# A change to a kernel

A Trainium2 kernel in raw Bass. Each change is traced through the code before it is run; then its result is given, and at the end why.

## The inputs

From the reference program:

~~~python
kernel_name = 'mk_cond_seq_d2_seqx_r4_29cc88'
~~~

The reference program's inputs, by name, type and shape:

~~~text
x: float32 [2, 1024, 288]
cond_1152: float32 [2, 288]
L0_cond_P: float32 [288, 64]
L0_cond_W: float32 [2016, 288]
L0_cond_b: float32 [2016]
L1_cond_qkv_w: float32 [288, 864]
L1_cond_qkv_b: float32 [864]
L1_cond_proj_w: float32 [288, 288]
L1_cond_proj_b: float32 [288]
L1_cond_fc1_w: float32 [288, 1152]
L1_cond_fc1_b: float32 [1152]
L1_cond_fc2_w: float32 [1152, 288]
L1_cond_fc2_b: float32 [288]
L1_cond_ada_w: float32 [288, 1728]
L1_cond_ada_b: float32 [1728]
~~~

## The kernel

This version passes the check below. Parts that the changes do not touch are left out, as marked.

~~~python
from contextlib import ExitStack
import concourse.bass as bass
from concourse import mybir
F32 = mybir.dt.float32
F16 = mybir.dt.float16
ALU = mybir.AluOpType
ACT = mybir.ActivationFunctionType
AX = mybir.AxisListType
B, T, D = 2, 1024, 288
R = 64
H, DH = 16, 18
MLP = 4 * D
P = 128
NT = B * T // P
CH = 512
# ... lines 16 to 19 left out
NSKEW = R * (R - 1) // 2
# ... lines 21 to 25 left out
def build(nc, x, c, pmat, wskew, bskew, qkv_w, qkv_b, proj_w, proj_b, fc1_w, fc1_b, fc2_w, fc2_b, ada_w, ada_b, out):
    with ExitStack() as ctx:
        def sb(name, shape, dt=F32):
            return ctx.enter_context(nc.sbuf_tensor(name, shape, dt))
        def sem(name):
            return ctx.enter_context(nc.semaphore(name))
        psum = ctx.enter_context(nc.psum_tensor("psum", [P, 8, 512], F32))
        bank = [psum[:, i, :] for i in range(8)]
        X = sb("X", [P, NT, D])
        big = sb("big", [P, 22528])
# ... lines 36 to 48 left out
        GATE0 = big[:, 12288:12288 + B * D].rearrange("p (b n) -> p b n", b=B)
        JUNK = big[0:WROWS, o:o + 4 * D].rearrange("p (a n) -> p a n", a=4)
        o += 6 * D
        assert o <= 22528 - 3 * B * T
        XT = big[:, 22528 - 3 * B * T:22528].rearrange("p (b t) -> p b t", b=3)
        stage = sb("stage", [P, 18 * D])
        SWQ = stage[:, 0:9 * D].rearrange("p (b n) -> p b n", b=3)
        SW2 = stage[:, 9 * D:18 * D].rearrange("p (b n) -> p b n", b=NF)
        WQ = sb("WQ", [P, 5, 3 * D], F16)
        WP = sb("WP", [P, B, 5, D], F16)
        W1 = sb("W1", [P, 5, MLP], F16)
        W2 = sb("W2", [P, 2, NF, D], F16)
        GATE = sb("GATE", [P, B, D])
        MOD = sb("MOD", [P, 4, 3, B])
# ... lines 63 to 68 stand in the diff
            n = 1
            for d in dims:
                n *= d
            a = scratch[0:rows, used[0]:used[0] + n]
            used[0] += n
# ... lines 74 to 78 left out
        VR = part(WROWS, 2, B, WTILES)
# ... lines 80 to 82 left out
        lowrow = sb("lowrow", [P, 1])
        primed = sb("primed", [P, 1])
# ... lines 85 to 88 left out
        CT = part(P, 3, B)
        SC = part(P, 3, 3, B)
# ... lines 91 to 99 left out
        UP = part(R, B, R)
        NEGI = part(P, R)
        XX = part(P, 2 * R)
        YY = part(P, 2, 2 * R)
# ... lines 104 to 107 left out
        GATEB = scratch[0:1, o:o + 2 * D].rearrange("p (g n) -> p g n", g=2)
        SC32 = scratch[:, o + 2 * D:o + 2 * D + 96].rearrange("p (b n) -> p b n", b=3)
        ST = sb("ST", [P, 2, 8, NT])
        MV = sb("MV", [P, 2, NT, 2])
        BN = sb("BN", [P, 2, 6])
        SELV = sb("SELV", [P, DH], F16)
        ident16 = sb("ident16", [P, P], F16)
        MX = sb("MX", [P, NCH, 64])
        MRT = sb("MRT", [64, NCH, P], F16)
        RD = sb("RD", [P, 2, 2, 16])
        o = 0
        DX = D + 64
        XN = scratch[:, o:o + 2 * TPC * DX].rearrange("p (a t n) -> p a t n", a=2, t=TPC)
        o += 2 * TPC * DX
# ... lines 122 to 128 stand in the diff
        assert o + 8 * D <= 4 * 2112 + 2 * D
        HQ = stage[:, 0:4096].bitcast(F16).rearrange("p (a w h c) -> p a w h c", a=TPC, w=2, h=H)
        TOK = scratch[:, 9312:9320]
        QKT = [big[:, 14336:22528].bitcast(F16).rearrange("p (w c) -> p w c", w=2),
               big[:, 0:8192].bitcast(F16).rearrange("p (w c) -> p w c", w=2)]
        VT = big[:, 8192:12288].bitcast(F16)
        E = big[:, 12288:12288 + 4 * CH].rearrange("p (a c n) -> p a c n", a=2, c=2)
        AO = stage[:, 0:NT * D].rearrange("p (b a e c d) -> p b a e c d", b=B, a=8, e=2, c=8)
        GT = [big[:, 0:NF * CH].bitcast(F16).rearrange("p (s f n) -> p s f n", s=2, f=NF),
              big[:, NF * CH:2 * NF * CH].bitcast(F16).rearrange("p (s f n) -> p s f n", s=2, f=NF)]
        G32 = big[:, 2 * NF * CH:2 * NF * CH + 2 * CH].rearrange("p (a n) -> p a n", a=2)
        YT = big[:, 2 * (NF + 1) * CH:2 * (NF + 1) * CH + 6 * D].rearrange("p (a n) -> p a n", a=6)
        B2ALL = stage[:, NT * D:NT * D + D]
        GB2 = scratch[:, 8704:8704 + B * D].rearrange("p (b n) -> p b n", b=B)
        vd = nc.dram_tensor("skew_entries", [B, NSKEW], F32, kind="Internal").ap()
# ... lines 144 to 175 left out
        col_ready, col_done = sem("col_ready"), sem("col_done")
        vcol_ready, vcol_done = sem("vcol_ready"), sem("vcol_done")
        mr_psum, mr_ready = sem("mr_psum"), sem("mr_ready")
        max_in = [sem(f"max_in{i}") for i in range(NCH)]
        mx_ready, mx_used = sem("mx_ready"), sem("mx_used")
        s_ready, exp_done = sem("s_ready"), sem("exp_done")
        vg_psum, vg_ready, pv_ready, o_sum, o_norm = (sem(n) for n in ("vg_psum", "vg_ready", "pv_ready", "o_sum", "o_norm"))
# ... lines 183 to 187 left out
        vg_clear, ot_ready, o_turned = sem("vg_clear"), sem("ot_ready"), sem("o_turned")
# ... lines 189 to 201 left out
        ADA_ROWS = ((0, 1, 3, 4), (2, 5))
# ... lines 203 to 206 left out
        for n, w in enumerate(work):
            pieces += [(n, p_) for p_ in range({"P'": 6, "mod": 3}.get(w, 4 if w[0] == "a" else 6 if w[1] == 3 else 4))]
# ... lines 209 to 211 left out
        LAG = 2
        EXP_AT = 44
        piece_at, k, short, thin = [], 7, set(range(ROWS_AT, ROWS_AT + 3)), set()
        for n, w in enumerate(work):
            zt = w in ((0, 3), (1, 3))
            each = 1 if zt else A_STEP.get(w, 4)
            if zt:
                k = max(k, ZT_AT)
            mine = [k + i // each for i in range(sum(1 for m, _ in pieces if m == n))]
# ... lines 221 to 223 left out
        def skew_now(k):
            n = B * (k - 7) if k < 12 else 5 + k - 7
            return range(n, min(n + (2 if k < 12 else 1), B * WTILES)) if k >= 7 else range(0)
# ... lines 227 to 229 left out
        assert sum(len(skew_now(k)) for k in range(V_END + 1)) == B * WTILES
# ... lines 231 to 237 left out
        TRB = [bank[0], bank[1]]
# ... lines 239 to 241 left out
        MXB, VB, PO = [bank[3], bank[4]], [bank[2], bank[7]], [bank[5], bank[6]]
        SB = [[bank[0], bank[1]], MXB]
        OB = VB
        FB = [bank[2], bank[3], bank[4]]
        YB = [bank[5], bank[6]]
        PARTS = ((0, 0, P), (1, 1, P), (2, 0, P), (3, 1, P), (0, 2, P), (1, 3, P), (4, 4, 98))
# ... lines 248 to 254 stand in the diff
        HALVES = 3 * DH
        MROWS = HALVES + 8
        jobs, slots = [], {}
        for pr in range(2 * NCH):
            for k in range(12 if pr < NCH else 8):
                slots.setdefault(6 * pr + 7 + k // 2, []).append(len(jobs))
                jobs.append((pr, k // 4, k % 4))
            for n in (0, 1):
                if pr == (4, 6)[n]:
# ... lines 264 to 274 stand in the diff
        assert max(slots) < NSLOT
        def unit(gu):
# ... lines 277 to 289 stand in the diff
            for b, (r0, n) in enumerate(BLK):
                sp.dma_start(PS[0:n, b, :], pmat[r0:r0 + n, :]).then_inc(in_p, 16)
            sp.wait_ge(ct_clear, 1)
            for b, (r0, n) in enumerate(BLK):
# ... lines 294 to 296 left out
            for i in (0, 2, 1, 3):
                b, a = divmod(TPC * i, 8)
                sp.dma_start(X[:, TPC * i:TPC * i + TPC, :], x[b].rearrange("(p a) d -> p a d", a=8)[:, a:a + TPC, :]).then_inc(in_x[i], 16)
            def staged(w, bias, dst, s_):
                sp.dma_start(dst[:, 0:2, :], w[0:2 * P, :].rearrange("(b p) n -> p b n", p=P)).then_inc(s_, 16)
                for g in range(3):
                    sp.dma_start(dst[32 * g:32 * g + 32, 2, :], w[2 * P:D, :]).then_inc(s_, 16)
                for g in range(2):
                    sp.dma_start(dst[96 + g:97 + g, 2, :], bias.rearrange("(a n) -> a n", a=1)).then_inc(s_, 16)
# ... lines 306 to 317 left out
            for i in range(0, R - 1, 2):
                at, rows = i * (2 * R - 1 - i) // 2, min(2, R - 1 - i)
                src = bass.AP(tensor=vd.tensor, offset=vd.offset + at, ap=[[R - 2 - i, rows], [NSKEW, B], [1, R - 1 - i]])
                sp.dma_start(UP[i:i + rows, :, i + 1:R], src, allow_slow_non_contiguous=True).then_inc(up_in, 16)
            sp.wait_ge(weights, 5)
            src = bass.AP(tensor=fc2_b.tensor, offset=fc2_b.offset, ap=[[0, P], [1, D]])
            sp.dma_start(B2ALL, src).then_inc(in_b2, 16)
            def max_row(n):
                if n < 2:
                    sp.wait_ge(col_done, JOB[("max", n)] + 1)
                else:
                    sp.wait_ge(mr_ready, n - 1)
                for c_ in range(2):
                    at = 32 * P * (n % 2)
                    row = QKT[n // 2][R * c_ + MROWS:R * c_ + MROWS + 1, 0, at:at + 32 * P]
                    sp.dma_start(row.rearrange("p (u j) -> p u j", u=32), MRT[32 * c_:32 * c_ + 32, n, :]).then_inc(max_in[n], 16)
# ... lines 334 to 341 left out
        def _(pool):
            steps = [0]
            def chain(ins):
                steps[0] += 1
                ins.then_inc(pool_step, 1)
                pool.wait_ge(pool_step, steps[0])
            pool.memset(CT[:, :, :], 0.0).then_inc(ct_clear, 1)
            chain(pool.memset(ident[:, :], 0.0))
            chain(pool.memset(below[:, :], -1.0))
            chain(pool.memset(GA[LOWER, :], 0.0))
            chain(pool.affine_select(out=ident[:, :], in_=ident[:, :], compare_op=ALU.not_equal, fill=1.0, base=0,
                                     pattern=[[-1, P]], channel_multiplier=1))
            for g in range(2):
                half = below[R * g:R * g + R, :]
                chain(pool.affine_select(out=half, in_=half, compare_op=ALU.is_gt, fill=0.0, base=LAG * g,
                                         pattern=[[-1, R + 2]], channel_multiplier=1))
            chain(pool.memset(SC32[:, :, :], 0.0))
            chain(pool.memset(ones[:, :], 1.0))
            chain(pool.tensor_scalar(TWO, ident[0:R, 0:R], 2.0, None, ALU.mult))
            pool.tensor_copy(GA[UPPER, R:2 * R], ident[0:R, 0:R]).then_inc(consts, 1)
            pool.wait_ge(consts, 1)
            for g in range(2):
                at = slice(R * g, R * g + R)
                chain(pool.tensor_scalar(NEGI[at, :], ident[at, at], -1.0, None, ALU.mult))
            pool.memset(UP[:, :, :], 0.0).then_inc(up_clear, 1)
            for g in range(2):
# ... lines 368 to 373 stand in the diff
            chain(pool.memset(lowrow[64:P, :], -1.0))
            chain(pool.affine_select(out=lowrow[96:P, :], in_=lowrow[96:P, :], compare_op=ALU.not_equal, fill=0.0, base=0,
                                     pattern=[[0, 1]], channel_multiplier=1))
            chain(pool.tensor_copy(SELV[:, :], ident[:, 0:DH]))
            for j in (DH, R, R + DH):
                chain(pool.tensor_tensor(SELV[:, :], SELV[:, :], ident[:, j:j + DH], ALU.add))
            for src, dst, n, s_ in ((SWQ, WQ, 3 * D, in_wq), (SW1, W1, MLP, in_w1)):
                pool.wait_ge(s_, 96)
                chain(pool.tensor_scalar(src[:, 0:2, :], src[:, 0:2, :], FINE, None, ALU.mult))
                chain(pool.tensor_copy(dst[:, 0:2, :], src[:, 0:2, :]))
                pool.tensor_tensor(dst[:, 2:4, :], src[:, 0:2, :], dst[:, 0:2, :], ALU.subtract).then_inc(weights, 1)
                r = slice(0, 98)
                chain(pool.tensor_scalar(src[r, 2, :], src[r, 2, :], FINE, None, ALU.mult))
                chain(pool.tensor_copy(dst[r, 4, :], src[r, 2, :]))
                chain(pool.tensor_scalar(dst[r, 4, :], dst[r, 4, :], lowrow[r, :], None, ALU.mult))
                pool.tensor_tensor(dst[r, 4, :], src[r, 2, :], dst[r, 4, :], ALU.add).then_inc(weights, 1)
            pool.wait_ge(in_w2, 16)
            chain(pool.tensor_scalar(SW2, SW2, FINE, None, ALU.mult))
            chain(pool.tensor_copy(W2[:, 0], SW2))
            pool.tensor_tensor(W2[:, 1], SW2, W2[:, 0], ALU.subtract).then_inc(weights, 1)
            chain(pool.tensor_copy(TOK, ident[:, 0:8]))
            for j in range(1, 16):
                chain(pool.tensor_tensor(TOK, TOK, ident[:, 8 * j:8 * j + 8], ALU.add))
            for i in range(TPC):
                hot = TOK.unsqueeze(1).broadcast_to([P, H, 8])
                chain(pool.tensor_scalar(HQ[:, i, 0, :, HALVES:MROWS], hot, MASK[0], None, ALU.mult))
                chain(pool.tensor_scalar(HQ[:, i, 1, :, HALVES:MROWS], hot, -MASK[1], MASK[1], ALU.mult, ALU.add))
                chain(pool.memset(HQ[:, i, 0, :, MROWS:R], 0.0))
                chain(pool.memset(HQ[:, i, 1, :, MROWS:R], MROW))
            pool.tensor_copy(ident16[:, :], ident[:, :]).then_inc(att_const, 1)
            pool.wait_ge(att_const, 1)
            pool.wait_ge(rot_psum, 3)
            for a_ in range(2):
                pool.memset(HT[96:P, a_, 4, :], FINE).then_inc(ht_ones, 1)
                pool.wait_ge(ht_ones, a_ + 1)
            pool.wait_ge(in_wp, 96)
            pool.wait_ge(fill_done, FG + 3)
            for b in range(B):
                r = slice(0, 98)
                chain(pool.tensor_tensor(WPG[:, 0:2, :], SWP[:, 0:2, :], GATE0[:, b, :].unsqueeze(1).broadcast_to([P, 2, D]), ALU.mult))
                chain(pool.tensor_copy(WP[:, b, 0:2, :], WPG[:, 0:2, :]))
                pool.tensor_tensor(WP[:, b, 2:4, :], WPG[:, 0:2, :], WP[:, b, 0:2, :], ALU.subtract).then_inc(folded, 1)
                chain(pool.tensor_tensor(WPG[r, 2, :], SWP[r, 2, :], GATE0[r, b, :], ALU.mult))
                chain(pool.tensor_copy(WP[r, b, 4, :], WPG[r, 2, :]))
                chain(pool.tensor_scalar(WP[r, b, 4, :], WP[r, b, 4, :], lowrow[r, :], None, ALU.mult))
# ... lines 419 to 425 left out
            for t in range(NT):
                pool.wait_ge(proj_mul, t + 1)
                pool.tensor_tensor(X[:, t, :], X[:, t, :], YT[:, t % 6, :], ALU.add).then_inc(x_mid, 1)
            for t in range(NT):
                pool.wait_ge(xn_main, TPC * (NCH + t // TPC) + t % TPC + 1)
                pool.wait_ge(g_low, NF * min(t // TPC + 1, TPC - 1) + 2 * (t % TPC) + 1)
                pool.tensor_tensor(X[:, t, :], X[:, t, :], GB2[:, t // 8, :], ALU.add).then_inc(x_bias, 1)
        @block.tensor
        def _(pe):
# ... lines 435 to 445 left out
            pe.matmul(BELOW, ident[:, :], below[:, :], start=True, stop=True).then_inc(two_ready, 1)
            clock(FILL[1], XX[:, :], KEEP)
            def filler(n, p_):
# ... lines 449 to 460 left out
                elif work[n][0] == "a":
# ... lines 462 to 465 left out
                    for j, v in enumerate(ADA_ROWS[int(work[n][-1])]):
                        o_, cols = f[32 * j:32 * j + 32, 0:D], slice(D * v, D * v + D)
# ... lines 468 to 491 left out
            def gate(n):
# ... lines 493 to 496 left out
                pe.matmul(f[:, 0:D], ident[0:R, row:row + 1].broadcast_to([R, P]), AD[0:R, 1, :], start=True, stop=True).then_inc(fill_ready, 1)
# ... lines 498 to 506 left out
            def exp_step(n):
# ... lines 508 to 510 left out
                src = YY[:, n % 2, :]
                for h in range(2):
                    cols = slice(R * h, R * h + R)
# ... lines 514 to 579 left out
            for b in range(B):
                g = slice(R * b, R * b + R)
                mm = pe.matmul(ROTP[g, 0:R], T1[g, :], V2[g, :], start=True, stop=True)
            mm.then_inc(rot_psum, 1)
            clock(PIV[1], ident[:, :], 2 * P)
            pe.wait_ge(rot_sb, 2)
            for b in range(B):
                g = slice(R * b, R * b + R)
                mm = pe.matmul(PIV[0][g, 0:D], NTs[g, :], PT2[g, :], start=True, stop=True)
            mm.then_inc(rot_psum, 1)
            clock(PIV[1], ident[:, :], 2 * P)
            pe.wait_ge(rot_sb, 3)
            def delta(t):
# ... lines 593 to 596 left out
                b, a = divmod(t, 8)
                g = slice(R * b, R * b + R)
                out = XB[t] if t < TPC else FILL[t % 2]
                pe.matmul(out[:, 0:D], ZT[g, P * a:P * a + P], ROT[g, :], start=t >= TPC, stop=True).then_inc(delta_ready, 1)
            def turn(n, blocks=(0, 1, 2)):
# ... lines 602 to 604 left out
                for b in blocks:
# ... lines 606 to 612 left out
                    for j in range(TPC):
                        cols = slice(P * j, P * j + P)
                        rows = 96 if b == 2 else P
# ... lines 616 to 619 left out
                        if n < NCH:
                            mm = pe.matmul(f[0:rows, cols], XN[:, n % 2, j, r0:r0 + rows], order[:, :], start=True, stop=True)
                            continue
                        if not attended:
                            mm = pe.transpose(f[0:rows, cols], XN[:, n % 2, j, r0:r0 + rows], ident[:, :])
# ... lines 625 to 649 stand in the diff
                for hh in range(4):
                    for c_ in range(2):
                        mm = pe.matmul(out[R * c_:R * c_ + 2 * DH, P * hh:P * hh + P],
                                       HV[:, slot + c_, 4 * q + hh, :, :].rearrange("p s d -> p (s d)"), ident16[:, :],
                                       start=True, stop=True)
                return mm
            def job(i):
# ... lines 657 to 659 left out
                if i >= 2:
                    pe.wait_ge(col_done, i - 1)
# ... lines 662 to 665 left out
                pr, w, q = jobs[i]
                pe.wait_ge(qk_low, 6 * pr + 3 + w + 1)
                if w == 2:
                    mm = v_columns(out, pr, q)
                else:
                    for hh in range(4):
                        for c_ in range(2):
                            mm = pe.matmul(out[R * c_:R * c_ + R, P * hh:P * hh + P], HQ[:, 2 * (pr % 2) + c_, w, 4 * q + hh, :],
                                           ident16[:, :], start=True, stop=True)
                mm.then_inc(col_ready, 1)
            def qkv(gu):
# ... lines 677 to 684 left out
                for p_, (a_, w_, r) in enumerate(PARTS):
                    if gu % NQ == 0 and p_ == 6:
                        pe.wait_ge(split_done, 3 * n + 3)
                    mm = pe.matmul(UB[gu % 2][:, 0:D], HT[0:r, n % 2, a_, P * a:P * a + P], WQ[0:r, w_, D * w:D * w + D],
# ... lines 689 to 692 left out
            for _ in range(3):
                clock(PIV[1], ident[:, :], 2 * P)
            for t in range(TPC, TPC + 2):
                delta(t)
                clock(PIV[1], ident[:, :], 2 * P)
# ... lines 698 to 700 left out
            for gu in range(NSLOT):
                n, m = divmod(gu, NQ)
# ... lines 703 to 706 left out
                for i in slots.get(gu, ()):
                    job(i)
                if gu in AHEAD:
                    maxima(AHEAD[gu])
                if n + 2 < NCH and m in DELTA_AT[n]:
                    delta(TPC * (n + 2) + DELTA_AT[n].index(m))
# ... lines 713 to 729 stand in the diff
                if q >= 2:
                    pe.wait_ge(vcol_done, 4 * (w - 4) + q - 1)
                v_columns(VB[q % 2], w, q).then_inc(vcol_ready, 1)
            def v_groups(w):
                if w < 4:
                    pe.wait_ge(col_done, JOB[(w, 2, 3)] + 1)
                else:
                    pe.wait_ge(vcol_done, 4 * (w - 4) + 4)
                if w >= 2:
                    pe.wait_ge(o_norm, 2 * (w - 1))
                for g in range(16):
                    for c_ in range(2):
                        r = R * c_
                        at = P * (16 * (w % 4) + g)
                        mm = pe.matmul(VB[c_][:, DH * g:DH * g + DH], VT[r:r + 2 * DH, at:at + P], SELV[r:r + 2 * DH, :],
# ... lines 745 to 773 stand in the diff
            scores(0)
            pe.wait_ge(col_done, len(jobs))
            v_groups(0)
            for st in range(UNITS + 3):
                if 1 <= st < UNITS:
                    scores(st)
                for s_ in later(st):
                    maxima(s_)
# ... lines 782 to 796 stand in the diff
                    pe.wait_ge(folded, 2 * B)
                for j in range(TPC):
                    t = TPC * (n - NCH) + j
                    if t >= 3:
                        pe.wait_ge(proj_mul, t - 2)
                    for p_, (a_, w_, r) in enumerate(PARTS):
                        if j == 0 and p_ == 6:
                            pe.wait_ge(split_done, 3 * n + 3)
                        mm = pe.matmul(QB[t % 3][:, 0:D], HT[0:r, n % 2, a_, P * j:P * j + P], WP[0:r, t // 8, w_, :], start=(p_ == 0), stop=(p_ == 6))
# ... lines 806 to 810 left out
            def fc1(n):
# ... lines 812 to 814 left out
                for m in range(NF):
                    if m in TURN1_AT.get(n, ()):
# ... lines 817 to 822 left out
                    for p_, (a_, w_, r) in enumerate(PARTS):
                        if m == 0 and p_ == 6:
                            pe.wait_ge(split_done, 3 * n + 3)
                        mm = pe.matmul(FB[idx % 3], W1[0:r, w_, P * m:P * m + P], HT[0:r, n % 2, a_, :], start=(p_ == 0), stop=(p_ == 6))
                    mm.then_inc(fc1_ready, 1)
            def fc2(n, j):
# ... lines 829 to 835 left out
                cols = slice(P * j, P * j + P)
                for f in range(NF):
                    if j == 0:
                        pe.wait_ge(g_low, NF * c_ + f + 1)
                    for a_, w_ in ((0, 0), (1, 0), (0, 1)):
                        mm = pe.matmul(YB[t % 2][:, 0:D], g[:, a_, f, cols], W2[:, w_, f, :], start=(f == 0 and a_ + w_ == 0), stop=(f == NF - 1 and w_ == 1))
# ... lines 842 to 847 left out
        def _(act):
            act.wait_ge(in_c, 48)
            act.activation(SC[:, 0], CT[:, :, :], ACT.Exp, scale=-1.0).then_inc(silu_e, 1)
            def fill_out(n):
# ... lines 852 to 860 left out
                elif work[n] == "mod":
                    act.wait_ge(consts, 2)
                    fv = f[:, 0:3 * P].rearrange("p (m v b) -> p v m b", m=3, v=4)[:, :, :, 0:B]
# ... lines 864 to 869 left out
                elif work[n][0] == "a":
                    g = int(work[n][-1])
                    rows = 32 * len(ADA_ROWS[g])
                    cp = act.copy(AD[0:rows, g, :], f[0:rows, 0:D])
                else:
                    i, b = work[n]
                    if b < 3:
                        k = BLK[b][1]
                        cp = act.copy(XT[0:k, b, CH * i:CH * i + CH], f[0:k, :])
                    else:
                        act.wait_ge(v_all, 1)
                        cp = act.copy(ZT[:, CH * i:CH * i + CH], f[:, :])
# ... lines 882 to 901 left out
                l, t0, k = NORMS[q]
                act.wait_ge(stats, q + 1)
                act.activation(ST[:, l, 1, t0:t0 + k], ST[:, l, 0, t0:t0 + k], ACT.Sqrt).then_inc(root2, 1)
            def turn_out(n, l, blocks=(0, 1, 2)):
# ... lines 906 to 912 stand in the diff
                    act.wait_ge(fc1_ready, NF * (n - 2 * NCH - 1))
                for b in blocks:
                    idx = 3 * n + b
                    act.wait_ge(tr_ready, idx + 1)
                    rows = 96 if b == 2 else P
                    batch = (n % NCH) // 2
                    src, high = (TR3[b] if l is None else TR0[b] if n == 0 else TRB[idx % 2])[0:rows, :], HT[0:rows, n % 2, 4 if b == 2 else b, :]
                    if l is None:
                        act.mul(high, src, FINE).then_inc(cast_done, 1)
# ... lines 922 to 924 left out
                    full = T32[0:rows, idx % 2, :]
                    for dst, s_ in ((full, t32_ready), (high, cast_done)):
                        act.activation(dst, src, ACT.Identity, scale=MOD[0:rows, 2 * l + 1, b, batch:batch + 1],
                                       bias=MOD[0:rows, 2 * l, b, batch:batch + 1]).then_inc(s_, 1)
            def high(gu):
# ... lines 930 to 933 left out
                src = UB[gu % 2][:, 0:D].rearrange("p (h d) -> p h d", h=H)
                if w == 2:
                    if n >= 2:
                        act.wait_ge(col_ready, JOB[(2 * (n - 2) + i // 2, 2, 3)] + 1)
                    act.mul(HV[:, 4 * (n % 2) + i, :, 0, :], src, QSCALE / (FINE * FINE)).then_inc(qk_high, 1)
                    return
                if n:
                    act.wait_ge(col_ready, JOB[(2 * (n - 1) + i // 2, w, 3)] + 1)
                dst = HQ[:, i, w, :, 0:HALVES].rearrange("p h (s d) -> p h s d", s=3)
                act.mul(dst[:, :, 0:2, :] if w else dst[:, :, 0:3:2, :], src.unsqueeze(2).broadcast_to([P, H, 2, DH]),
                        QSCALE / (FINE * FINE)).then_inc(qk_high, 1)
            def job_out(i):
                act.wait_ge(col_ready, i + 1)
                src = CB[i % 2]
                if jobs[i][0] == "max":
                    act.mul(MRT[:, jobs[i][1], :], src[0:64, 0:P], 1.0 / MROW).then_inc(col_done, 1)
                    return
                pr, w, q = jobs[i]
                if pr == NCH:
# ... lines 953 to 961 stand in the diff
            norm_root(0)
            turn_out(0, 0)
            for gu in range(NSLOT):
                n, m = divmod(gu, NQ)
# ... lines 966 to 971 left out
                for i in slots.get(gu, ()):
# ... lines 973 to 979 left out
            def exponentials(s_):
                act.wait_ge(s_ready, s_ + 1)
                if s_ >= 2:
                    act.wait_ge(pv_ready, s_ - 1)
                act.activation(E[:, s_ % 2, :, :], psum[:, 3:5, :] if s_ > PAIRED and s_ % 2 else psum[:, 0:2, :], ACT.Exp, scale=DH ** -0.5 / (QSCALE * QSCALE)).then_inc(exp_done, 1)
            def v_out(w):
                act.wait_ge(vg_psum, w + 1)
# ... lines 987 to 1006 stand in the diff
                if st == 0:
                    v_out(0)
# ... lines 1009 to 1022 stand in the diff
                    act.wait_ge(x_mid, t - 5)
                act.mul(YT[:, t % 6, :], QB[t % 3][:, 0:D], 1.0 / (FINE * FINE)).then_inc(proj_mul, 1)
            act.activation(primed[:, :], ones[:, 0:1], ACT.Sqrt)
            turn_out(NCH, None)
# ... lines 1027 to 1036 left out
            def gelu(n):
                for m in range(NF):
                    if m in TURN1_AT.get(n, ()):
# ... lines 1040 to 1050 left out
        def _(dve):
# ... lines 1052 to 1057 left out
            def silu_cond():
# ... lines 1059 to 1063 left out
                dve.tensor_tensor(SC32[:, :, 0:B], SC[:, 2], CT[:, :, :], ALU.mult).then_inc(silu, 1)
# ... lines 1065 to 1077 left out
            def exp_out(n):
                dst = YY[:, (n + 1) % 2, :]
# ... lines 1080 to 1095 left out
            for k in range(LAST):
                j = k - LAG
                if k <= R:
                    at = slice(R if k == R else 0, P if k >= LAG else R)
# ... lines 1100 to 1103 left out
                    dve.reciprocal(RI[at, k:k + 1], PIV[k % 2][at, 0:1]).then_inc(piv_inv, 1)
# ... lines 1105 to 1108 left out
                    dve.scalar_tensor_tensor(out=GA[at, k + 1:R + k + 1], in0=PIV[k % 2][at, 1:R + 1], scalar=CO[at, k:k + 1],
                                             in1=GA[at, k + 1:R + k + 1], op0=ALU.mult, op1=ALU.add).then_inc(new, 1)
# ... lines 1111 to 1116 left out
                if k == V_END:
                    dve.wait_ge(v_sum, B * WTILES)
                    dve.tensor_tensor(VR[:, 1], VR[:, 0], BRP.unsqueeze(1).broadcast_to([WROWS, B, WTILES]), ALU.add).then_inc(v_all, 1)
                if -1 <= k - EXP_AT - 2 < NEXP:
                    exp_out(k - EXP_AT - 2)
                if k == R - 1:
                    dve.wait_ge(piv_inv, R)
                    dve.tensor_tensor_reduce(DJ, RI[UPPER, 0:R], ident[0:R, 0:R], 0.25, 0.0, ALU.mult, ALU.add, dg[:, 0:1]).then_inc(diag, 1)
# ... lines 1125 to 1127 left out
            dve.tensor_reduce(dg[:, 1:2], SG[LOWER, :], AX.X, ALU.add).then_inc(diag, 1)
# ... lines 1129 to 1142 left out
            def stat(l, t):
# ... lines 1144 to 1146 left out
                dve.bn_stats(BN[:, t % 2, :], XB[t][:, 0:D] if t < TPC and l == 0 else X[:, t, :]).then_inc(bn_s, 1)
# ... lines 1148 to 1168 left out
            def source(n, l, tiles=range(TPC)):
                if 2 <= n < NCH or n >= 2 * NCH + 2:
                    dve.wait_ge(tr_ready, 3 * n - 3)
                for j in tiles:
                    t = TPC * (n % NCH) + j
                    dve.tensor_scalar(XN[:, n % 2, j, 0:D], X[:, t, :], MV[:, l, t, 0:1], ST[:, l, 6, t:t + 1],
# ... lines 1175 to 1180 left out
            def split(n, blocks=(0, 1, 2)):
                for b in blocks:
                    idx = 3 * n + b
                    dve.wait_ge(cast_done, idx + 1)
                    rows = slice(32, 64) if b == 2 else slice(0, P)
                    low = HT[rows, n % 2, 4 if b == 2 else 2 + b, :]
                    high = HT[rows, n % 2, 4 if b == 2 else b, :]
                    if NCH <= n < 2 * NCH:
                        dve.scalar_tensor_tensor(out=low, in0=TR3[b][rows, :], scalar=FINE, in1=high,
                                                 op0=ALU.mult, op1=ALU.subtract).then_inc(split_done, 1)
                    else:
                        dve.wait_ge(t32_ready, 3 * modulated(n) + b + 1)
# ... lines 1193 to 1201 stand in the diff
                dve.tensor_tensor(X[:, t, :], FILL[t % 2][:, 0:D], X[:, t, :], ALU.add).then_inc(x_rot, 1)
                if not measured:
                    return
                dve.wait_ge(x_rot, t)
                if t % TPC:
# ... lines 1207 to 1225 left out
            def low(gu):
                n, i, a, w = unit(gu)
                dve.wait_ge(qk_high, gu + 1)
                src = UB[gu % 2][:, 0:D].rearrange("p (h d) -> p h d", h=H)
                if w == 2:
                    hi, lo = HV[:, 4 * (n % 2) + i, :, 0, :], HV[:, 4 * (n % 2) + i, :, 1, :]
                else:
                    hi = HQ[:, i, w, :, 0:DH]
                    lo = HQ[:, i, w, :, 2 * DH:3 * DH] if w else HQ[:, i, w, :, DH:2 * DH]
                dve.scalar_tensor_tensor(out=lo, in0=src, scalar=QSCALE / (FINE * FINE), in1=hi,
                                         op0=ALU.mult, op1=ALU.subtract).then_inc(qk_low, 1)
            for gu in range(NSLOT):
                n, m = divmod(gu, NQ)
# ... lines 1239 to 1251 left out
                if gu in AHEAD:
                    maximum(AHEAD[gu])
# ... lines 1254 to 1263 left out
            dve.memset(scratch[:, 0:4 * CH], 0.0).then_inc(vg_clear, 1)
            dve.wait_ge(vg_clear, 1)
            dve.memset(VG.rearrange("p a c g d -> p (a c g) d")[:, :, DH:DH + 1], 1.0).then_inc(vg_clear, 1)
            def normalise(w):
                n, q = divmod(w, 2)
                b = n // 2
                if w == 0:
                    dve.wait_ge(weights, 5)
                for c_ in range(2):
                    i = 2 * w + c_
                    dve.wait_ge(o_turned, i + 1)
                    if w:
                        dve.wait_ge(o_norm, i - 1)
                    po = OB[c_].rearrange("p (g d) -> p g d", g=16)
                    dve.reciprocal(RD[:, w % 2, c_, :], po[:, :, DH]).then_inc(o_sum, 1)
                    dve.wait_ge(o_sum, i + 1)
                    dve.tensor_tensor(AO[:, b, :, :, TPC * (n % 2) + 2 * c_ + q, :],
# ... lines 1281 to 1305 stand in the diff
                    dve.wait_ge(x_mid, t + 1)
                    stat(1, t)
            split(NCH)
            split(NCH + 1)
# ... lines 1310 to 1326 left out
            def gelu_split(n):
                c_ = n - 2 * NCH
                for m in range(NF):
                    if m in TURN1_AT.get(n, ()):
# ... lines 1331 to 1350 left out
            def result(n, j):
# ... lines 1352 to 1358 left out
                dve.tensor_tensor(YT[:, t % 6, :], YT[:, t % 6, :], X[:, t, :], ALU.add).then_inc(y_ready, 1)
# ... lines 1360 to 1382 left out
~~~

## The check

Each version is built for the chip and then run in the instruction-level simulator with its race detector on. The run must end, and the outputs must be finite and agree with the reference within bounds. A version can fail by a data race, a semaphore race, a deadlock, NaN or inf, wrong values, a read of memory that it has not written, or a refusal by the build. The simulator fills memory that was never written with NaN and refuses most reads of bytes that still belong to an earlier tile. The race detector takes semaphore waits and drains, with what follows from them, as order. Queue order serves between TensorE's matmuls and transposes, except in the row-tile case below; on another engine it does not order a compute instruction's write after an earlier compute instruction's read, whatever the distance. It also counts as data races, when nothing orders them, two engines on one PSUM bank and 32-partition quadrant, reads included; two matmuls from different row tiles of one tiling mode into one bank and quadrant; and two Pool instructions in which different Q7 cores both read or both write the same 16 partitions, the cores being counted from each operand's start partition. A wait on an engine's compute instruction covers its earlier compute instructions. Most reads of SBUF or PSUM bytes last written under another tensor's name are refused, padding included.

## Change 1, to the kernel above

~~~diff
--- before.py
+++ after.py
@@ -63,6 +63,7 @@
         ident = sb("ident", [P, P])
         ones = sb("ones", [P, P])
         order = sb("order", [P, P])
+        pairs = sb("pairs", [P, P])
         scratch = sb("scratch", [P, 9320])
         used = [0]
         def part(rows, *dims):
@@ -122,7 +123,7 @@
         T32 = scratch[:, o:o + 2 * CH].rearrange("p (a n) -> p a n", a=2)
         VG = scratch[:, 0:4 * CH].rearrange("p (a c g d) -> p a c g d", a=2, c=2, g=16)
         o += 2 * CH
-        OT = [scratch[:, o + a_ * 5 * CH // 2:o + a_ * 5 * CH // 2 + CH] for a_ in range(2)]
+        OT = scratch[:, o:o + 2 * CH].rearrange("p (a e j) -> p a e j", a=8, e=2)
         HT = scratch[:, o:o + 5 * CH].bitcast(F16).rearrange("p (a s n) -> p a s n", a=2, s=5)
         o += 5 * CH
         HV = scratch[:, o:o + 8 * D].bitcast(F16).rearrange("p (a h s d) -> p a h s d", a=8, h=H, s=2)
@@ -248,7 +249,8 @@
         TILES = (0, 2, 1, 3)
         NQ = 3 * TPC
         UB, CB = [bank[2], bank[5]], [bank[6], bank[7]]
-        UNITS = 16 * B
+        UNITS = 8 * B
+        HALF = P // 2
         QSCALE = 8.0
         MROW = 16.0
         MASK = (240.0, -60000.0)
@@ -264,11 +266,10 @@
                     slots.setdefault((36, 48)[n], []).append(len(jobs))
                     jobs.append(("max", n))
         JOB = {j: i for i, j in enumerate(jobs)}
-        AHEAD = {24 + 3 * s_ // 2: s_ for s_ in range(16)}
-        LATER = {st: 1 for st in range(16)}
-        ROWS_LATER, ROWS_BANK = {8: 2, 16: 3}, {8: VB[0], 16: MXB[0]}
-        PAIRED = 18
-        DVE_AT = 17
+        AHEAD = {24 + 3 * s_: s_ for s_ in range(8)}
+        LATER = {st: 1 for st in range(8)}
+        ROWS_LATER, ROWS_BANK = {4: 2, 8: 3}, {4: VB[0], 8: MXB[0]}
+        PAIRED = 8
         GATE_AT = 1
         EXP_TABLE_AT = 2 * NQ + 1
         NSLOT = 6 * 2 * NCH + 7 + 4
@@ -277,13 +278,14 @@
             n, i = divmod(gu, NQ)
             return n, i // 3, TILES[i // 3], i % 3
         def later(st):
-            return [16 + sum(LATER.get(i, 0) for i in range(st)) + k for k in range(LATER.get(st, 0))]
+            return [8 + sum(LATER.get(i, 0) for i in range(st)) + k for k in range(LATER.get(st, 0))]
         NORMS = [(0, TPC * n, TPC) for n in range(NCH)] + [(1, 0, TPC), (1, TPC, TPC), (1, 8, 8)]
-        def operand(s_, c_, w, g, rows):
-            b, u = divmod(s_, 16)
-            return QKT[b][R * c_:R * c_ + rows, w, P * (4 * u + g):P * (4 * u + g + 1)]
+        def operand(s_, c_, w, g, e, rows):
+            b, u = divmod(s_, 8)
+            at = P * (8 * u + g) + HALF * e
+            return QKT[b][R * c_:R * c_ + rows, w, at:at + HALF]
         def columns(dst, first, q):
-            return dst[:, P * first:P * (first + 16)].rearrange("p (v h m) -> p h v m", v=16, h=H)[:, 4 * q:4 * q + 4]
+            return dst[:, P * first:P * (first + 16)].rearrange("p (v h m) -> p h v m", v=32, h=H)[:, 4 * q:4 * q + 4]
         block = ctx.enter_context(nc.Block())
         @block.sync
         def _(sp):
@@ -368,6 +370,9 @@
                 for h in range(2):
                     chain(pool.tensor_copy(II[R * g:R * g + R, R * h:R * h + R], ident[R * g:R * g + R, R * g:R * g + R]))
             chain(pool.tensor_copy(order.rearrange("p (v m) -> p v m", v=16), ident.rearrange("p (m v) -> p v m", m=8)))
+            for e in range(2):
+                chain(pool.tensor_copy(pairs.rearrange("p (h e m) -> p e h m", h=H, e=2)[:, e],
+                                       ident[:, P // 2 * e:P // 2 * e + P // 2].rearrange("p (h m) -> p h m", h=H)))
             pool.memset(MOD[:, :, :, :], 0.0).then_inc(consts, 1)
             pool.wait_ge(consts, 2)
             chain(pool.memset(lowrow[:, :], 0.0))
@@ -625,25 +630,26 @@
                             continue
                         at = D * (TPC * (n - NCH) + j) + r0
                         if b < 2:
-                            mm = pe.transpose(f[:, cols], stage[:, at:at + P], ident[:, :])
+                            mm = pe.transpose(f[:, cols], stage[:, at:at + P], pairs[:, :])
                         else:
                             for g in range(3):
-                                mm = pe.matmul(f[32 * g:32 * g + 32, cols], stage[:, at:at + 32], ident[:, :], start=True, stop=True)
+                                mm = pe.matmul(f[32 * g:32 * g + 32, cols], stage[:, at:at + 32], pairs[:, :], start=True, stop=True)
                     mm.then_inc(tr_ready, 1)
             def maxima(s_):
-                if s_ % 4 == 0:
-                    pe.wait_ge(col_done, JOB[(s_ // 4, 1, 3)] + 1)
+                if s_ % 2 == 0:
+                    pe.wait_ge(col_done, JOB[(s_ // 2, 1, 3)] + 1)
                 if s_ == 0:
                     pe.wait_ge(x_rot, NT)
                 else:
                     pe.wait_ge(mx_used, s_)
-                for g in range(4):
-                    for c_ in range(2):
-                        mm = pe.matmul(MXB[c_][:, P * g:P * g + P], operand(s_, c_, 0, g, MROWS), operand(s_, c_, 1, g, MROWS),
-                                       start=True, stop=True)
+                for g in range(8):
+                    for e in range(2):
+                        for c_ in range(2):
+                            mm = pe.matmul(MXB[c_][HALF * e:HALF * e + HALF, HALF * g:HALF * g + HALF], operand(s_, c_, 0, g, e, MROWS),
+                                           operand(s_, c_, 1, g, e, MROWS), start=True, stop=True)
                 mm.then_inc(mx_ready, 1)
             def max_turn(out, n):
-                pe.wait_ge(mx_used, 8 * (n + 1))
+                pe.wait_ge(mx_used, 4 * (n + 1))
                 return pe.transpose(out[0:64, 0:P], MX[:, n, :], ident[:, :])
             def v_columns(out, pr, q):
                 slot = 4 * (pr // 2 % 2) + 2 * (pr % 2)
@@ -713,17 +719,19 @@
                 if GATE_AT <= gu < GATE_AT + 4:
                     gate(FG + 1 + gu - GATE_AT)
             def scores(s_):
-                if s_ % 8 == 0:
-                    pe.wait_ge(max_in[s_ // 8], 32)
+                if s_ % 4 == 0:
+                    pe.wait_ge(max_in[s_ // 4], 32)
                 if 1 <= s_ <= PAIRED:
                     pe.wait_ge(exp_done, s_)
                 if s_ > PAIRED:
                     pe.wait_ge(exp_done, s_ - 1)
                     pe.wait_ge(mr_ready, 2)
-                for g in range(4):
-                    for c_ in range(2):
-                        mm = pe.matmul(SB[s_ % 2 if s_ > PAIRED else 0][c_][:, P * g:P * g + P], operand(s_, c_, 1, g, MROWS + 1),
-                                       operand(s_, c_, 0, g, MROWS + 1), start=True, stop=True)
+                for g in range(8):
+                    for e in range(2):
+                        for c_ in range(2):
+                            mm = pe.matmul(SB[s_ % 2 if s_ > PAIRED else 0][c_][HALF * e:HALF * e + HALF, HALF * g:HALF * g + HALF],
+                                           operand(s_, c_, 1, g, e, MROWS + 1), operand(s_, c_, 0, g, e, MROWS + 1),
+                                           start=True, stop=True)
                 mm.then_inc(s_ready, 1)
             def v_late(w, q):
                 pe.wait_ge(vg_ready, w)
@@ -745,29 +753,32 @@
                                        start=True, stop=True)
                 mm.then_inc(vg_psum, 1)
             def values(s_):
-                w, q = divmod(s_, 4)
+                w, q2 = divmod(s_, 2)
                 pe.wait_ge(exp_done, s_ + 1)
-                if q == 0:
+                if q2 == 0:
                     pe.wait_ge(vg_ready, w + 1)
-                for c_ in range(2):
-                    if q == 0 and w:
-                        pe.wait_ge(ot_ready, 2 * w + c_ - 1)
-                    for g in range(4):
-                        mm = pe.matmul(PO[c_][32 * g:32 * g + 32, P * q:P * q + P], VG[:, w % 2, c_, 4 * q + g, :],
-                                       E[:, s_ % 2, c_, P * g:P * g + P], start=True, stop=True)
+                    if w:
+                        pe.wait_ge(ot_ready, 2 * w)
+                for q in (2 * q2, 2 * q2 + 1):
+                    for c_ in range(2):
+                        for g in range(4):
+                            for e in range(2):
+                                rows, at, to = slice(HALF * e, HALF * e + HALF), HALF * (4 * (q % 2) + g), HALF * (4 * c_ + q)
+                                mm = pe.matmul(PO[e][32 * g:32 * g + 32, to:to + HALF], VG[rows, w % 2, c_, 4 * q + g, :],
+                                               E[rows, s_ % 2, c_, at:at + HALF], start=True, stop=True)
                 mm.then_inc(pv_ready, 1)
             def turn_values(w):
-                pe.wait_ge(vg_ready, min(w + 2, UNITS // 4))
+                pe.wait_ge(vg_ready, min(w + 2, UNITS // 2))
                 if w == 1:
                     pe.wait_ge(mr_ready, 1)
                 if w:
                     pe.wait_ge(o_norm, 2 * w)
-                if 4 <= w + 2 < UNITS // 4:
+                if 4 <= w + 2 < UNITS // 2:
                     pe.wait_ge(vcol_done, 4 * (w - 2) + 4)
+                pe.wait_ge(ot_ready, 2 * w + 2)
                 for c_ in range(2):
-                    pe.wait_ge(ot_ready, 2 * w + c_ + 1)
                     for q in range(4):
-                        mm = pe.transpose(OB[c_][:, P * q:P * q + P], OT[c_][:, P * q:P * q + P], ident[:, :])
+                        mm = pe.transpose(OB[c_][:, P * q:P * q + P], OT[:, 4 * c_ + q, :, :].rearrange("p e j -> p (e j)"), ident[:, :])
                     mm.then_inc(o_turned, 1)
             pe.wait_ge(cast_done, 3 * NCH)
             pe.wait_ge(col_done, JOB[(NCH - 1, 2, 3)] + 1)
@@ -782,15 +793,15 @@
                 if 1 <= st <= UNITS:
                     values(st - 1)
                 if st in ROWS_LATER:
-                    pe.wait_ge(vg_ready, st // 4 + 1)
+                    pe.wait_ge(vg_ready, st // 2 + 1)
                     max_turn(ROWS_BANK[st], ROWS_LATER[st]).then_inc(mr_psum, 1)
-                if st % 4 < 2 and 4 <= st // 4 + 1 < UNITS // 4:
-                    for q in range(2 * (st % 4), 2 * (st % 4) + 2):
-                        v_late(st // 4 + 1, q)
-                if st >= 4 and st % 4 == 2:
-                    turn_values(st // 4 - 1)
-                if st % 4 == 3 and st // 4 + 1 < UNITS // 4:
-                    v_groups(st // 4 + 1)
+                if st % 2 == 0 and 4 <= st // 2 + 1 < UNITS // 2:
+                    for q in range(4):
+                        v_late(st // 2 + 1, q)
+                if st >= 2 and st % 2 == 1:
+                    turn_values(st // 2 - 1)
+                if st % 2 == 1 and st // 2 + 1 < UNITS // 2:
+                    v_groups(st // 2 + 1)
             def project(n):
                 pe.wait_ge(split_done, 3 * n + 2)
                 if n == NCH:
@@ -906,7 +917,7 @@
                 if 2 <= n < NCH:
                     act.wait_ge(qk_ready, NQ * (n - 1))
                 elif n < NCH + 2 and l is None:
-                    act.wait_ge(o_turned, 2 * (UNITS // 4))
+                    act.wait_ge(o_turned, 2 * (UNITS // 2))
                 elif NCH < n < 2 * NCH + 2:
                     act.wait_ge(proj_ready, TPC * (n - NCH - 1))
                 elif n >= 2 * NCH + 2:
@@ -953,9 +964,9 @@
                     act.wait_ge(x_rot, NT)
                     act.wait_ge(folded, 2 * B)
                 if w == 2:
-                    act.copy(columns(VT, 16 * pr, q)[0:R + 2 * DH], src[0:R + 2 * DH, :].rearrange("p (h v m) -> p h v m", h=4, v=16)).then_inc(col_done, 1)
+                    act.copy(columns(VT, 16 * pr, q)[0:R + 2 * DH], src[0:R + 2 * DH, :].rearrange("p (h v m) -> p h v m", h=4, v=32)).then_inc(col_done, 1)
                 else:
-                    act.copy(columns(QKT[pr // 4][:, w, :], 16 * (pr % 4), q), src.rearrange("p (h v m) -> p h v m", h=4, v=16)).then_inc(col_done, 1)
+                    act.copy(columns(QKT[pr // 4][:, w, :], 16 * (pr % 4), q), src.rearrange("p (h v m) -> p h v m", h=4, v=32)).then_inc(col_done, 1)
             for t in range(TPC):
                 act.wait_ge(bn_s, 2 * t + 1)
                 act.copy(X[:, t, :], XB[t][:, 0:D]).then_inc(x_rot, 1)
@@ -987,20 +998,20 @@
                 if w == 0:
                     act.wait_ge(vg_clear, 2)
                 if w >= 2:
-                    act.wait_ge(pv_ready, 4 * w - 4)
+                    act.wait_ge(pv_ready, 2 * w - 2)
                 for c_ in range(2):
                     cp = act.mul(VG[:, w % 2, c_, :, 0:DH], VB[c_][:, 0:16 * DH].rearrange("p (g d) -> p g d", g=16), 1.0 / QSCALE)
                 cp.then_inc(vg_ready, 1)
             def values_out(w):
-                act.wait_ge(pv_ready, 4 * w + 4)
+                act.wait_ge(pv_ready, 2 * w + 2)
                 if w >= 1:
                     act.wait_ge(o_turned, 2 * w)
-                for c_ in range(2):
-                    act.copy(OT[c_], PO[c_]).then_inc(ot_ready, 1)
+                for e in range(2):
+                    act.copy(OT[:, :, e, :], PO[e].rearrange("p (a j) -> p a j", a=8)).then_inc(ot_ready, 1)
             def v_late_out(w, q):
                 act.wait_ge(vcol_ready, 4 * (w - 4) + q + 1)
                 act.copy(columns(VT, 16 * (w - 4), q)[0:R + 2 * DH],
-                         VB[q % 2][0:R + 2 * DH, :].rearrange("p (h v m) -> p h v m", h=4, v=16)).then_inc(vcol_done, 1)
+                         VB[q % 2][0:R + 2 * DH, :].rearrange("p (h v m) -> p h v m", h=4, v=32)).then_inc(vcol_done, 1)
             for st in range(UNITS + 1):
                 if st < UNITS:
                     exponentials(st)
@@ -1009,14 +1020,13 @@
                 if st in ROWS_LATER:
                     act.wait_ge(mr_psum, ROWS_LATER[st] - 1)
                     act.mul(MRT[:, ROWS_LATER[st], :], ROWS_BANK[st][0:64, 0:P], 1.0 / MROW).then_inc(mr_ready, 1)
-                if st < DVE_AT:
-                    if st >= 4 and st % 4 == 0:
-                        values_out(st // 4 - 1)
-                    if st % 4 < 2 and st // 4 + 1 == 4:
-                        for q in range(2 * (st % 4), 2 * (st % 4) + 2):
-                            v_late_out(st // 4 + 1, q)
-                if st % 4 == 3 and st // 4 + 1 < UNITS // 4:
-                    v_out(st // 4 + 1)
+                if st >= 2 and st % 2 == 0:
+                    values_out(st // 2 - 1)
+                    if st // 2 + 1 == 4:
+                        for q in range(4):
+                            v_late_out(st // 2 + 1, q)
+                if st % 2 == 1 and st // 2 + 1 < UNITS // 2:
+                    v_out(st // 2 + 1)
             def product_out(t):
                 act.wait_ge(proj_ready, t + 1)
                 if t >= 6:
@@ -1193,9 +1203,9 @@
                         dve.tensor_tensor(low, T32[rows, idx % 2, :], high, ALU.subtract).then_inc(split_done, 1)
             def maximum(s_):
                 dve.wait_ge(mx_ready, s_ + 1)
-                n, u = divmod(s_, 8)
-                dve.tensor_reduce(MX[:, n, :].rearrange("p (c g) -> p c g", c=2)[:, :, 4 * u:4 * u + 4],
-                                  psum[:, 3:5, :].rearrange("p a (g c) -> p a g c", g=4), AX.X, ALU.max,
+                n, u = divmod(s_, 4)
+                dve.tensor_reduce(MX[:, n, :].rearrange("p (c g) -> p c g", c=2)[:, :, 8 * u:8 * u + 8],
+                                  psum[:, 3:5, :].rearrange("p a (g c) -> p a g c", g=8), AX.X, ALU.max,
                                   negate=True).then_inc(mx_used, 1)
             def rotated(t, measured=True):
                 dve.wait_ge(delta_ready, t + 1)
@@ -1281,25 +1291,18 @@
                                       po[:, :, 0:DH].rearrange("p (a e) d -> p a e d", e=2),
                                       RD[:, w % 2, c_, :].rearrange("p (a e) -> p a e", e=2).unsqueeze(3).broadcast_to([P, 8, 2, DH]),
                                       ALU.mult).then_inc(o_norm, 1)
-            def values_out(w):
-                dve.wait_ge(pv_ready, 4 * w + 4)
-                dve.wait_ge(o_turned, 2 * w)
-                for c_ in range(2):
-                    dve.tensor_copy(OT[c_], PO[c_]).then_inc(ot_ready, 1)
             def v_late_out(w, q):
                 dve.wait_ge(vcol_ready, 4 * (w - 4) + q + 1)
                 dve.tensor_copy(columns(VT, 16 * (w - 4), q)[0:R + 2 * DH],
-                                VB[q % 2][0:R + 2 * DH, :].rearrange("p (h v m) -> p h v m", h=4, v=16)).then_inc(vcol_done, 1)
+                                VB[q % 2][0:R + 2 * DH, :].rearrange("p (h v m) -> p h v m", h=4, v=32)).then_inc(vcol_done, 1)
             for st in range(UNITS + 3):
                 for s_ in later(st):
                     maximum(s_)
-                if st >= DVE_AT and st % 4 == 0:
-                    values_out(st // 4 - 1)
-                if st % 4 < 2 and 4 < st // 4 + 1 < UNITS // 4:
-                    for q in range(2 * (st % 4), 2 * (st % 4) + 2):
-                        v_late_out(st // 4 + 1, q)
-                if st >= 4 and st % 4 == 2:
-                    normalise(st // 4 - 1)
+                if st % 2 == 0 and 4 < st // 2 + 1 < UNITS // 2:
+                    for q in range(4):
+                        v_late_out(st // 2 + 1, q)
+                if st >= 2 and st % 2 == 1:
+                    normalise(st // 2 - 1)
             dve.wait_ge(o_norm, UNITS // 2)
             def middle(t0, k):
                 for t in range(t0, t0 + k):
~~~

### Trace

1. Hunks in order.
- `pairs`: new [P,P] fp32 SBUF tensor, 512 bytes a partition.
- `OT`: one [P,8,2,64] view in place of two [P,512] pieces, over HT.
- `UNITS` 32 to 16, `HALF` = 64; `AHEAD`, `LATER`, `ROWS_*`, `PAIRED` rescaled, `DVE_AT` dropped.
- `later`, `operand`, `columns`: 64-column blocks, 32 groups of 4 tokens.
- Pool builds `pairs`; `turn` uses it for the attended blocks.
- `maxima`, `scores`, `values`: 64-row tiles; banks 3, 4, 0, 1, 5, 6.
- `turn_values`, PE, ACT and DVE schedules; `values_out` is on ACT only.
- `maximum`: 8 groups a unit. `dve.wait_ge(o_norm, UNITS // 2)` keeps its text.

2. Space. Printed tensors: X 18432, big 90112, stage 20736, WQ 8640, WP 5760, W1 11520, W2 10368 (NF = 9), GATE 2304, MOD 96, ident/ones/order 1536, scratch 37280, lowrow and primed 8, ST 1024, MV 256, BN 48, SELV 36, ident16 256, MX 1024, MRT 1024, RD 256: 210716 bytes. With `pairs` 211228, against about 208 KiB (the usable figure on the Trainium skill's SBUF page). That leaves about 1,600 bytes before padding, and lines that may hold more tensors are left out. A refusal is not shown; some risk stays.

3. Layout. `columns` with v=32 has m = 2048/(32*16) = 4. Token p = 8v+m sits in group 2v + m//4, so column 128v + 64e + 4h + m%4 with e = m//4. `operand` gives `P*(8u+g)+HALF*e`; u=7, g=7, e=1 ends at 8192, the width of QKT. Mask rows go by p%8; the four tokens of a half keep different codes. Both sides of each copy are [rows,4,32,4]. The columns fit.

4. `maxima`: K=62 at row 64c_, output `MXB[c_][64e:64e+64, 64g:64g+64]`. Do different row tiles meet in one bank? Row tile c_ goes to bank 3+c_ alone. Scores: K=63, bank by c_ too. In `values` the row tile is e (K=64, M=32) and the output is `PO[e]`, bank 5+e; `to` runs 64*(4c_+q) over 0..448, so all 512 columns and four quadrants are filled. Every matmul has start and stop, so clearing bits elsewhere in a bank harms no sum. Row start 64 and column starts 32g are legal tile positions. No bank is shared between row tiles.

5. Do E and VG agree? For s=2w+q2, `at` = 64*(4*(q%2)+g) spans the eight groups. E has keys on partitions 64e and queries on columns. VG partition 64e+j comes from VT block 16*(w%4)+4q+g, whose 128 columns are both halves. Unit 3: w=1, q=2,3, blocks 8..15 of that pair, the same columns as `operand` with u=3. Correct.

6. `values_out` copies PO[e] as (a=8, j=64) to `OT[:, :, e, :]`. The transpose of `OT[:, 4*c_+q]` puts row (e,j) into OB[c_] at 128q+32g+d, so `normalise` still finds group 4q+g. OB partitions are now (m//4, h, m%4), where before they were (h, m). `pairs` column (h,e,m) is ident column 64e+4h+m, so in.T @ pairs restores (h, m).

7. Does `pe.transpose(..., pairs[:, :])` permute? The Trainium skill's TensorE page gives a transpose as `out = in.T @ identity`, with data as one operand. By that formula a permutation matrix reorders the columns. That the other operand may be a non-identity is not said outright; a residue of risk remains. Block 2 uses plain matmul, which certainly permutes.

8. First write of `pairs`: each Pool copy is chained, both precede the MOD memset that raises consts to 2. ACT waits consts 2 for "mod", and PE waits on later ACT semaphores, so the order reaches PE long before turn(NCH).

9. OT overlay. Base 3840 in scratch; HT half 0 is slices of 256 words, so OT covers slices 0..3 of half 0 and stops at 4864, the start of slice 4. The FINE rows at `HT[96:P, a_, 4, :]` survive. Slices 2 and 3 were written by DVE and read by PE in qkv; ACT's first OT write waits pv_ready 2, after those reads. DVE rewrites them in split(NCH) behind cast_done, which ACT raises after o_turned 16. Ordered.

10. Maxima ahead: s=0..7 at slots 24..45. Job ("max",0) at slot 36 needs mx_used 4 (s=3, slot 33); ("max",1) at 48 needs 8 (s=7, slot 45). Later: s=8..15 at st 0..7. max_turn(2) at st 4 needs 12 (s=11, st 3); max_turn(3) at st 8 needs 16 (s=15, st 7). MX columns 32c+8u+g fill 64, and `max_row` sends 32 blocks from each c. scores(8) waits max_in[2], fed by mr_ready 1 at ACT st 4. No cycle.

11. Score banks: s=8 uses banks 0,1 after exp_done 8. s=9 uses 3,4 after exp_done 8 and mr_ready 2; DVE's last read there is covered by mx_used 16. s=10 waits exp_done 9, so exp(8) has read banks 0,1. `exponentials` uses the same parity.

12. First trips: ACT st 2 values_out(0) needs pv_ready 2 (PE st 2). PE st 3 values(2) needs ot_ready 2; turn_values(0) needs vg_ready 2 and ot_ready 2; v_groups(2) needs o_norm 2 from DVE st 3. Middle: ACT st 6 values_out(2) needs pv_ready 6 and o_turned 4; PE st 6 raises pv_ready 6 before v_late(4), whose vcol_done 1 comes from ACT right after. PE st 7 turn_values(2) needs vcol_done 4 and ot_ready 6. Last: values(15) at PE st 16, values_out(7) at ACT st 16, turn and normalise at st 17, inside range(19). These waits resolve.

13. Bank 2 at st 4: max_turn waits vg_ready 3; v_groups(2) had waited o_norm 2; turn_values(1) waits mr_ready 1. VG reuse: v_out(w) waits 2w-2, exactly the last values of w-2. vcol_done passes from ACT (w=4) to DVE (w>=5), but PE takes 4 before issuing v_late(5), so each wait has one set of increments.

14. `dve.wait_ge(o_norm, UNITS // 2)` now asks 8, while o_norm still reaches 16. Does a DVE access need the rest? The following printed work is stat(1) on X and split into HT, neither of which normalise touches; AO is read by PE. The PE wait in `turn` is left out. If it also counts by UNITS, turn(4) and turn(5) read batch 0, complete at 8, but bank reuse beside normalise could race. A later wait on split_done covers every normalise for batch 1, since a wait on an engine's compute instruction covers its earlier compute instructions. Nothing printed breaks.

15. Forecast: no certain fault. The stale o_norm count is the most suspicious line, then the transposition by `pairs`, then space. The riskiest new access, OT over HT slices 2 and 3, is closed by pv_ready before and `act.wait_ge(o_turned, 2 * (UNITS // 2))` after. A pass is the likelier result.

Verdict before the run: it passes the check (chance of passing: 70 in 100).

### Result

The version passed the check. It also gave the right result on a Trainium2 chip.

## Why change 1 passed

A near version failed with a data race:

~~~text
PsumBankConflict: PSUM bank conflict (core 0): PE WRITE(psum) and the earlier PE WRITE(psum) both use PSUM bank 6, partitions 0-31, and nothing orders them: the earlier instruction is PE instruction #1999 and engine PE is only synchronized with PE instructions through #1933. PSUM collision: two Tensor Engine matmuls from different row tiles (stationary operands at SBUF partitions 64 and 0, tiling mode 64x32) write the same PSUM bank quadrant (partitions 0-31 and 0-31) without ordering. The PE array runs different row tiles of one tiling mode concurrently; on trn2 this is NRT error 1004 (PSUM_COLLISION) at 4 or more fp32 columns per matmul and silently wrong sums at 1-2 columns.
[cut]
~~~

From that version to this one (the hunks that bear on the fault; 2 others are left out):

~~~diff
--- before.py
+++ after.py
@@ -761,11 +761,10 @@
                         pe.wait_ge(ot_ready, 2 * w)
                 for q in (2 * q2, 2 * q2 + 1):
-                    for turn_ in range(2):
+                    for c_ in range(2):
                         for g in range(4):
                             for e in range(2):
-                                c_, at = (e + turn_) % 2, HALF * (4 * (q % 2) + g)
-                                rows = slice(HALF * e, HALF * e + HALF)
-                                mm = pe.matmul(PO[c_][32 * g:32 * g + 32, P * q + HALF * e:P * q + HALF * e + HALF],
-                                               VG[rows, w % 2, c_, 4 * q + g, :], E[rows, s_ % 2, c_, at:at + HALF], start=True, stop=True)
+                                rows, at, to = slice(HALF * e, HALF * e + HALF), HALF * (4 * (q % 2) + g), HALF * (4 * c_ + q)
+                                mm = pe.matmul(PO[e][32 * g:32 * g + 32, to:to + HALF], VG[rows, w % 2, c_, 4 * q + g, :],
+                                               E[rows, s_ % 2, c_, at:at + HALF], start=True, stop=True)
                 mm.then_inc(pv_ready, 1)
             def turn_values(w):
@@ -1008,6 +1007,6 @@
                 if w >= 1:
                     act.wait_ge(o_turned, 2 * w)
-                for c_ in range(2):
-                    act.copy(OT[c_], PO[c_]).then_inc(ot_ready, 1)
+                for e in range(2):
+                    act.copy(OT[:, :, e, :], PO[e].rearrange("p (a j) -> p a j", a=8)).then_inc(ot_ready, 1)
             def v_late_out(w, q):
                 act.wait_ge(vcol_ready, 4 * (w - 4) + q + 1)
~~~

`values` now contracts over 64-row tiles, so the PE array has row tiles at SBUF partitions 0 and 64. The check counts two matmuls from different row tiles of one tiling mode into one bank and quadrant as a race, and TensorE queue order does not serve across row tiles. The Trainium skill's PSUM page has the same rule for the chip.

The line that keeps it right is `PO[e][32 * g:32 * g + 32, to:to + HALF]`. The bank follows `e`, which also sets `rows`. `to` = 64*(4*c_+q) places both `c_` in different columns of that bank, and `act.copy(OT[:, :, e, :], ...)` puts the halves side by side again.

The near version chose the bank by `c_ = (e + turn_) % 2`, so `PO[1]`, bank 6, received rows 64 in turn 0 and rows 0 in turn 1. The message names bank 6, partitions 0-31, stationary operands at 64 and 0, mode 64x32. The likely pair is `g` = 0, `e` = 1 of turn 0 and `g` = 0, `e` = 0 of turn 1. Separate columns did not help. `maxima` and `scores` are safe because row tile and bank both follow `c_`.

The trace in hindsight. The forecast was right. Step 4 decided it: the output bank goes by `e`, the row tile, in `values`, and by `c_` in `maxima` and `scores`. The recounts agree: 211228 bytes, OT at 3840 to 4864, last operand end at 8192, `o_norm` reaching 16.

The result settles step 2's doubt about space and step 7's about `pe.transpose` with `pairs`, the latter on the chip too. Step 14 rested on the left-out PE wait in `turn`. The halved DVE wait on `o_norm` did no harm in this run. Waits on `split_done` are printed in `project`, but the calls that would place the batch 1 `turn` behind them are not.

To carry over. When a matmul's contraction is cut into row tiles, check that within each PSUM bank and quadrant every matmul of one tiling mode comes from the same row tile, or that a wait or an explicit drain stands between them; disjoint columns are not enough.
